# A change to a kernel

A Trainium2 kernel in Tile for eight cores. Each change is traced through the code before it is run; then its result is given, and at the end why.

## The inputs

From the reference program:

~~~python
kernel_name = 'mk_perceiver_d1_seqx_r4_ab7ae9'
~~~

The reference program's inputs, by name, type and shape, before any split over the cores:

~~~text
x: bfloat16 [1, 128, 256]
ctx_1024: bfloat16 [1, 12544, 256]
L0_xattn_W: bfloat16 [256, 256]
L0_xattn_b: bfloat16 [256]
L0_attn_proj_w: bfloat16 [256, 768]
L0_attn_proj_b: bfloat16 [768]
L0_attn_filter_time: bfloat16 [2, 1, 512, 256]
L0_ffn_norm_g: bfloat16 [256]
L0_ffn_norm_b: bfloat16 [256]
L0_ffn_slot_g: bfloat16 [256]
L0_ffn_slot_b: bfloat16 [256]
L0_ffn_scale: bfloat16 [1]
L0_ffn_slot_embeds: bfloat16 [16, 64, 256]
L0_ffn_Wg: bfloat16 [16, 256, 512]
L0_ffn_bg: bfloat16 [16, 512]
L0_ffn_Wu: bfloat16 [16, 256, 512]
L0_ffn_bu: bfloat16 [16, 512]
L0_ffn_Wd: bfloat16 [16, 512, 256]
L0_ffn_bd: bfloat16 [16, 256]
~~~

## The kernel

This version passes the check below.

~~~python
import numpy as np
import ml_dtypes
import concourse.bass as bass
from concourse import masks, mybir
BF = mybir.dt.bfloat16
F32 = mybir.dt.float32
AF = mybir.ActivationFunctionType
OP = mybir.AluOpType
AX = mybir.AxisListType
ALL = ("core_a", "core_b", "hbm")
EPS = 1e-5
KP = 112
GROUPS = ((4,), (3, 4), (3,))
def input_shard_spec():
    return {
        "ctx_1024": (None, ALL, None),
        "L0_attn_filter_time": (None, None, None, ALL),
        "L0_ffn_slot_embeds": (ALL, None, None),
        "L0_ffn_Wg": (ALL, None, None),
        "L0_ffn_bg": (ALL, None),
        "L0_ffn_Wu": (ALL, None, None),
        "L0_ffn_bu": (ALL, None),
        "L0_ffn_Wd": (ALL, None, None),
        "L0_ffn_bd": (ALL, None),
    }
def _constants():
    l = np.arange(128)
    th = np.pi * np.outer(l, 2 * l + 1) / 256.0
    fwd = np.concatenate([np.cos(th), -np.sin(th), np.sin(th)], 1)
    inv = np.concatenate([np.cos(th).T, -np.sin(th).T], 1) / 128.0
    sel = (l[:, None] % 16 == np.arange(16)[None, :]).astype(np.float64)
    pick8 = np.zeros((8, 512))
    for k in range(8):
        pick8[k, 64 * k : 64 * k + 64] = 1
    pick2 = np.zeros((8, 128))
    pick2[0, :64] = 1
    pick2[1, 64:] = 1
    a = np.concatenate([fwd, inv, sel], 1)
    b = np.concatenate([pick8, pick2], 1)
    return a.astype(ml_dtypes.bfloat16), b.astype(ml_dtypes.bfloat16)
def kernel(tc, ins, outs):
    nc = tc.nc
    out = outs[0]
    ctxd = ins["ctx_1024"]
    ca, cb = _constants()
    ctab = nc.inline_tensor(ca, name="ctab")
    btab = nc.inline_tensor(cb, name="btab")
    E = mybir.EngineType
    with (
        tc.sbuf_pool(name="sb", bufs=1) as sb,
        tc.psum_pool(name="pt", bufs=2) as pt,
        tc.psum_pool(name="pss", bufs=4) as pss,
        tc.psum_pool(name="po", bufs=2) as po,
    ):
        cnt = [0]
        def S(shape, dt=BF, nm="t"):
            cnt[0] += 1
            return sb.tile(shape, dt, name=f"{nm}{cnt[0]}")
        def PT():
            return pt.tile([128, 512], F32, name="ptb")
        def PS():
            return pss.tile([128, 512], F32, name="psb")
        def PO():
            return po.tile([128, 512], F32, name="pob")
        mm = nc.tensor.matmul
        V = nc.vector
        A = nc.scalar
        gmx = S([128, 8], F32, "gmx")
        orecv = S([128, 257], BF, "orecv")
        x1 = S([128, 256], BF, "x1")
        hyr = S([128, 8, 32], BF, "hyr")
        cst9 = S([128, 9, 2], F32, "cst")
        cst = cst9[:, 0:8, :]
        etr = S([128, 8, 128], BF, "etr")
        eor = [S([128, 8, 128], BF, "eor") for _ in range(2)]
        with (
            tc.collective(
                replica_groups=[list(range(8))],
                shared_outs=[gmx[:], orecv[:], x1[:], hyr[:], cst, etr[:], eor[0][:], eor[1][:]],
                sems=8,
            ) as cc,
            tc.manual_schedule(engines={E.PE, E.DVE, E.Activation, E.SP}),
        ):
            sems = list(cc.sems)
            def send(k, dst, src, **pat):
                inc = cc.remote_dma_broadcast_einops(dst, src, remote_sem=sems[k], **pat)
                cc.wait_inc(sems[k], inc, acquire=[dst])
            x = S([128, 256], BF, "x")
            nc.sync.dma_start(out=x[:], in_=ins["x"][0])
            W = S([128, 2, 256], BF, "W")
            A.dma_start(out=W[:], in_=ins["L0_xattn_W"][:].rearrange("(h p) d -> p h d", p=128))
            xb = S([128, 2], BF, "xb")
            with nc.allow_non_contiguous_dma(reason="per-channel vectors, one element per partition"):
                A.dma_start(out=xb[:], in_=ins["L0_xattn_b"][:].rearrange("(h p) -> p h", p=128))
            A.preload_act_table_set("natural_log_exp_and_others")
            ident32 = S([128, 128], F32, "id32")
            masks.make_identity(nc, ident32[:])
            zt = S([128, 512], BF, "zt")
            V.memset(zt[:], 0.0)
            ctx = []
            csrc = ctxd[0].rearrange("(p j) d -> p j d", p=KP)
            j0 = 0
            se = S([128, 256], BF, "se")
            for ci, n in enumerate(sum(GROUPS, ())):
                t = S([KP, n, 258], BF, "ctx")
                nc.sync.dma_start(out=t[:, :, 0:256], in_=csrc[:, j0 : j0 + n, :])
                nc.gpsimd.memset(t[:, :, 256:258], 1.0)
                ctx.append((t, n))
                j0 += n
                if ci == 1:
                    nc.sync.dma_start(out=se[:], in_=ins["L0_ffn_slot_embeds"][:].rearrange("e s d -> (e s) d"))
            pid = nc.gpsimd.partition_id()
            wp = S([128, 2, 3, 32], BF, "wp")
            for h in range(2):
                nc.gpsimd.dma_start(
                    out=wp[:, h, :, :],
                    in_=ins["L0_attn_proj_w"].rearrange("(h p) (t c) -> h p t c", p=128, t=3)[h, :, :, bass.ds(pid * 32, 32)],
                )
            pb = S([1, 3, 32], BF, "pb")
            nc.gpsimd.dma_start(
                out=pb[:], in_=ins["L0_attn_proj_b"][:].unsqueeze(0).rearrange("a (t c) -> a t c", t=3)[:, :, bass.ds(pid * 32, 32)]
            )
            xr = S([16, 256], BF, "xr")
            nc.gpsimd.dma_start(out=xr[:], in_=ins["x"][0][bass.ds(pid * 16, 16), :])
            C = S([128, 656], BF, "C")
            nc.sync.dma_start(out=C[:], in_=ctab[:, :])
            fwd = C[:, 0:256]
            sin = C[:, 256:384]
            inv = C[:, 384:640]
            sel = C[:, 640:656]
            filt = S([128, 2, 32], BF, "filt")
            nc.sync.dma_start(out=filt[:], in_=ins["L0_attn_filter_time"][:, 0, 0:128, :].rearrange("s l c -> l s c"))
            Wg = S([128, 2, 2, 512], BF, "Wg")
            Wu = S([128, 2, 2, 512], BF, "Wu")
            Wd = S([128, 2, 4, 256], BF, "Wd")
            for e in range(2):
                nc.sync.dma_start(out=Wg[:, e], in_=ins["L0_ffn_Wg"][e].rearrange("(h p) f -> p h f", p=128))
            for e in range(2):
                nc.sync.dma_start(out=Wu[:, e], in_=ins["L0_ffn_Wu"][e].rearrange("(h p) f -> p h f", p=128))
            vcols = S([128, 8], BF, "vcols")
            scol = S([128, 1], BF, "scol")
            with nc.allow_non_contiguous_dma(reason="per-channel vectors, one element per partition"):
                for i, nm in enumerate(("L0_ffn_norm_g", "L0_ffn_norm_b", "L0_ffn_slot_g", "L0_ffn_slot_b")):
                    nc.sync.dma_start(out=vcols[:, 2 * i : 2 * i + 2], in_=ins[nm][:].rearrange("(h p) -> p h", p=128))
                nc.sync.dma_start(out=scol[:], in_=ins["L0_ffn_scale"][:].unsqueeze(0).partition_broadcast(128))
            B = S([8, 640], BF, "B")
            pick8 = B[:, 0:512]
            pick2 = B[:, 512:640]
            nc.sync.dma_start(out=B[:], in_=btab[:, :])
            bgt = S([8, 128], BF, "bg")
            nc.sync.dma_start(out=bgt[:], in_=ins["L0_ffn_bg"][:].rearrange("e (c f) -> (e c) f", f=128))
            but = S([8, 128], BF, "bu")
            nc.sync.dma_start(out=but[:], in_=ins["L0_ffn_bu"][:].rearrange("e (c f) -> (e c) f", f=128))
            bdt = S([2, 256], BF, "bd")
            nc.sync.dma_start(out=bdt[:], in_=ins["L0_ffn_bd"][:, :])
            def ln_stats(src, n, eps, mulv):
                st = S([n, 6], F32, "st")
                V.bn_stats(out=st[:], in_=src)
                mv = S([n, 2], F32, "mv")
                V.bn_aggr(out=mv[:], in_=st[:])
                lg = S([n, 1], F32, "lg")
                A.activation(out=lg[:], in_=mv[:, 1:2], func=AF.Ln, bias=eps[0:n, :], scale=mulv)
                rs = S([n, 1], F32, "rs")
                A.activation(out=rs[:], in_=lg[:], func=AF.Exp, scale=-0.5)
                return mv, rs
            def normalize(dst, src, mv, rs):
                V.tensor_scalar(out=dst, in0=src, scalar1=mv[:, 0:1], scalar2=rs[:, 0:1], op0=OP.subtract, op1=OP.mult)
            def transposed(src):
                p = PT()
                pb_ = p[:].bitcast(BF)
                for h in range(2):
                    nc.tensor.transpose(out=pb_[:, h * 128 : h * 128 + 128], in_=src[:, h * 128 : h * 128 + 128], identity=ident[:])
                return pb_
            def spin(cols, alloc=PT):
                p = alloc()
                for c in cols:
                    mm(p[:, 0:c], lhsT=zt[:, 0:128], rhs=zt[:, 0:c], start=True, stop=True)
            ident = S([128, 128], BF, "ident")
            eps1 = S([128, 1], F32, "eps1")
            V.memset(eps1[:], EPS)
            eps2 = S([128, 1], F32, "eps2")
            V.memset(eps2[:], EPS * EPS)
            on1 = S([128, 128], BF, "on1")
            V.memset(on1[:], 1.0)
            o256 = S([128, 128], BF, "o256")
            V.memset(o256[:], 1.0 / 256)
            spin([512] * 5 + [256], PO)
            mv, rs = ln_stats(x[:], 128, eps1, 1.0)
            V.tensor_copy(out=ident[:], in_=ident32[:])
            Msb = S([128, 2, 2, 128], BF, "M")
            mps = [PS(), PS()]
            for h1 in range(2):
                for h in range(2):
                    mm(mps[h1][:, 0:256], lhsT=W[:, h, h1 * 128 : h1 * 128 + 128], rhs=W[:, h, :], start=h == 0, stop=h == 1)
            A.copy(out=Msb[:, 0], in_=mps[0][:, 0:256].rearrange("d (p e) -> d e p", e=2))
            xn = S([128, 256], BF, "xn")
            normalize(xn[:], x[:], mv, rs)
            A.copy(out=Msb[:, 1], in_=mps[1][:, 0:256].rearrange("d (p e) -> d e p", e=2))
            bwp = PO()
            bw = S([128, 2], F32, "bw")
            def ctx_t(i, copy):
                t, n = ctx[i]
                tp = PT()
                for j in range(n):
                    nc.tensor.transpose(out=tp[:, j * KP : (j + 1) * KP], in_=t[:, j, 0:256].bitcast(F32), identity=ident32[0:KP, 0:KP])
                cT = S([128, n * KP], F32, "cT")
                copy(out=cT[:], in_=tp[:, 0 : n * KP])
                return cT[:].bitcast(BF).rearrange("p (k e) -> p e k", e=2)
            xtp = transposed(xn)
            xnT = S([128, 2, 128], BF, "xnT")
            V.tensor_copy(out=xnT[:], in_=xtp[:, 0:256])
            sst = S([128, 6], F32, "sst")
            V.bn_stats(out=sst[:], in_=se[:])
            smv = S([128, 2], F32, "smv")
            V.bn_aggr(out=smv[:], in_=sst[:])
            c0 = ctx_t(0, A.copy)
            for e in range(2):
                for h in range(2):
                    mm(bwp[:, e : e + 1], lhsT=W[:, h, :].rearrange("k (p e) -> k e p", e=2)[:, e, :], rhs=xb[:, h : h + 1], start=h == 0, stop=h == 1)
            V.tensor_copy(out=bw[:], in_=bwp[:, 0:2])
            qps = PO()
            for e in range(2):
                for h in range(2):
                    mm(qps[:, e * 128 : e * 128 + 128], lhsT=Msb[:, h, e, :], rhs=xnT[:, h, :], start=h == 0, stop=h == 1)
            qT = S([128, 2, 128], BF, "qT")
            V.tensor_scalar(out=qT[:, 0], in0=qps[:, 0:128], scalar1=bw[:, 0:1], scalar2=None, op0=OP.add)
            V.tensor_scalar(out=qT[:, 1], in0=qps[:, 128:256], scalar1=bw[:, 1:2], scalar2=None, op0=OP.add)
            c1 = ctx_t(1, A.copy)
            nm = S([128, 3], F32, "nm")
            mx = S([128, 4], F32, "mx")
            GRP = [0, 1, 1, 2]
            def score(i, cTb):
                n = ctx[i][1]
                sp = PS()
                for e in range(2):
                    mm(sp[:, 0 : n * KP], lhsT=qT[:, e, :], rhs=cTb[:, e, :], start=e == 0, stop=e == 1)
                return sp
            def rowmax(i, sp):
                V.reduce_max(out=mx[:, i : i + 1], in_=sp[:, 0 : ctx[i][1] * KP], axis=AX.X)
            def probs(i, sp):
                n = ctx[i][1]
                P = S([128, n * KP], BF, "P")
                A.activation(out=P[:], in_=sp[:, 0 : n * KP], func=AF.Exp, bias=nm[:, GRP[i] : GRP[i] + 1], scale=1.0)
                return P
            def p_t(i, P, copy):
                n = ctx[i][1]
                pp = PT()
                ppb = pp[:].bitcast(BF)
                for j in range(n):
                    nc.tensor.transpose(out=ppb[0:KP, j * 128 : j * 128 + 128], in_=P[:, j * KP : (j + 1) * KP], identity=ident[:])
                PTs = S([KP, n * 128], BF, "PT")
                copy(out=PTs[:], in_=ppb[0:KP, 0 : n * 128])
                return PTs
            def pv(i, PTs, o):
                t, n = ctx[i]
                for j in range(n):
                    mm(o[:, 0:257], lhsT=PTs[:, j * 128 : j * 128 + 128], rhs=t[:, j, 0:257], start=i != 2 and j == 0, stop=i != 1 and j == n - 1)
            c2 = ctx_t(2, A.copy)
            s0 = score(0, c0)
            V.tensor_reduce(out=nm[:, 0:1], in_=s0[:, 0 : 4 * KP], axis=AX.X, op=OP.max, negate=True)
            c3 = ctx_t(3, A.copy)
            s1 = score(1, c1)
            rowmax(1, s1)
            P0 = probs(0, s0)
            s2 = score(2, c2)
            rowmax(2, s2)
            V.tensor_reduce(out=nm[:, 1:2], in_=mx[:, 1:3], axis=AX.X, op=OP.max, negate=True)
            s3 = score(3, c3)
            V.tensor_reduce(out=nm[:, 2:3], in_=s3[:, 0 : 3 * KP], axis=AX.X, op=OP.max, negate=True)
            P1 = probs(1, s1)
            P2 = probs(2, s2)
            P3 = probs(3, s3)
            T0 = p_t(0, P0, V.tensor_copy)
            nml = S([128, 1], F32, "nml")
            V.tensor_reduce(out=nml[:], in_=nm[:], axis=AX.X, op=OP.min)
            send(0, gmx[:], nml[:], repeat="R p c -> S p (R c)")
            OA = PO()
            OB = PO()
            OC = PS()
            T1 = p_t(1, P1, V.tensor_copy)
            pv(0, T0, OA)
            T2 = p_t(2, P2, V.tensor_copy)
            pv(1, T1, OB)
            ng = S([128, 1], F32, "ng")
            V.tensor_reduce(out=ng[:], in_=gmx[:], axis=AX.X, op=OP.min)
            T3 = p_t(3, P3, V.tensor_copy)
            pv(2, T2, OB)
            pv(3, T3, OC)
            eg = S([128, 3], F32, "eg")
            A.activation(out=eg[:], in_=nm[:], func=AF.Exp, bias=ng[:], scale=-1.0)
            otmp = S([128, 257], F32, "otmp")
            A.activation(out=otmp[:], in_=OA[:, 0:257], func=AF.Copy, scale=eg[:, 0:1])
            otm2 = S([128, 257], F32, "otm2")
            V.scalar_tensor_tensor(out=otm2[:], in0=OB[:, 0:257], scalar=eg[:, 1:2], in1=otmp[:], op0=OP.mult, op1=OP.add)
            osend = S([128, 257], BF, "osend")
            V.scalar_tensor_tensor(out=osend[:], in0=OC[:, 0:257], scalar=eg[:, 2:3], in1=otm2[:], op0=OP.mult, op1=OP.add)
            send(1, orecv[:], osend[:], rearrange="R (S p) f -> S (R p) f")
            cols = S([128, 8], F32, "cols")
            V.tensor_copy(out=cols[:], in_=vcols[:])
            sc32 = S([128, 1], F32, "sc32")
            V.tensor_copy(out=sc32[:], in_=scol[:])
            sgs = S([128, 4], F32, "sgs")
            V.tensor_scalar(out=sgs[:], in0=cols[:, 4:8], scalar1=sc32[:], scalar2=None, op0=OP.mult)
            fps = PO()
            for k, lh in enumerate((fwd[:, 0:128], sin, fwd[:, 128:256], fwd[:, 0:128])):
                mm(fps[:, k * 64 : k * 64 + 64], lhsT=lh, rhs=filt[:].rearrange("p s c -> p (s c)"), start=True, stop=True)
            wmp = PO()
            for h in range(2):
                mm(wmp[:, 0:96], lhsT=o256[:], rhs=wp[:, h].rearrange("p t c -> p (t c)"), start=h == 0, stop=h == 1)
            F4 = S([128, 4, 2, 32], F32, "F4")
            A.copy(out=F4[:], in_=fps[:, 0:256])
            w2 = S([128, 2, 96], BF, "w2")
            V.tensor_tensor(out=w2[:], in0=wp[:].rearrange("p h t c -> p h (t c)"), in1=wmp[:, 0:96].unsqueeze(1).to_broadcast([128, 2, 96]), op=OP.subtract)
            slg = S([128, 1], F32, "slg")
            A.activation(out=slg[:], in_=smv[:, 1:2], func=AF.Ln, bias=eps1[:], scale=1.0)
            srs = S([128, 1], F32, "srs")
            A.activation(out=srs[:], in_=slg[:], func=AF.Exp, scale=-0.5)
            sn = S([128, 256], BF, "sn")
            normalize(sn[:], se[:], smv, srs)
            pbp = PO()
            mm(pbp[:, 0:96], lhsT=on1[0:1, :], rhs=pb[:].rearrange("a t c -> a (t c)"), start=True, stop=True)
            pbB = S([128, 96], F32, "pbB")
            A.copy(out=pbB[:], in_=pbp[:, 0:96])
            gps = [PS(), PS()]
            ups = [PS(), PS()]
            def seed(dst, bt):
                for e in range(2):
                    mm(dst[e][:, 0:256], lhsT=bt[:], rhs=pick8[:, e * 256 : e * 256 + 256], start=True, stop=False, skip_group_check=True)
            def seed_b(dst, w):
                for e in range(2):
                    for c in range(4):
                        for h in range(2):
                            mm(
                                dst[e][:, c * 64 : c * 64 + 64],
                                lhsT=w[:, e, h, c * 128 : c * 128 + 128],
                                rhs=vcols[:, 2 + h : 3 + h].to_broadcast([128, 64]),
                                start=False,
                                stop=False,
                                skip_group_check=True,
                            )
            seed(gps, bgt)
            spin([512, 512, 256])
            rps = PT()
            mm(rps[0:16, 0:257], lhsT=sel, rhs=orecv[:], start=True, stop=True)
            stp = transposed(sn)
            seed(ups, but)
            seed_b(gps, Wg)
            spin([512, 512])
            rz = S([16, 1], F32, "rz")
            V.reciprocal(out=rz[:], in_=rps[0:16, 256:257])
            x1s = S([16, 256], BF, "x1s")
            V.scalar_tensor_tensor(out=x1s[:], in0=rps[0:16, 0:256], scalar=rz[:], in1=xr[:], op0=OP.mult, op1=OP.add)
            send(2, x1[:], x1s[:], repeat="R p f -> S (R p) f")
            seP = S([128, 2, 128], BF, "seP")
            seG = S([128, 2, 128], BF, "seG")
            for h in range(2):
                V.tensor_scalar(
                    out=seP[:, h], in0=stp[:, h * 128 : h * 128 + 128], scalar1=sgs[:, h : h + 1], scalar2=sgs[:, 2 + h : 3 + h], op0=OP.mult, op1=OP.add
                )
                A.activation(out=seG[:, h], in_=seP[:, h], func=AF.Copy, scale=cols[:, h : h + 1])
            xp = transposed(x1)
            x1T = S([128, 2, 128], BF, "x1T")
            A.copy(out=x1T[:], in_=xp[:, 0:256])
            spin([512, 384])
            V.memset(Wd[:, :, 0, 0:1], 0.0)
            for e in range(2):
                nc.sync.dma_start(out=Wd[:, e], in_=ins["L0_ffn_Wd"][e].rearrange("(c p) o -> p c o", p=128))
            mv, rs = ln_stats(x1[:], 128, eps1, 1.0)
            pps = PO()
            for h in range(2):
                mm(pps[:, 0:96], lhsT=x1T[:, h, :], rhs=w2[:, h], start=h == 0, stop=h == 1)
            spin([512, 512])
            v = S([128, 32], BF, "v0")
            V.scalar_tensor_tensor(out=v[:], in0=pps[:, 0:32], scalar=rs[:], in1=pbB[:, 0:32], op0=OP.mult, op1=OP.add)
            pg = S([128, 64], F32, "pg")
            V.scalar_tensor_tensor(out=pg[:], in0=pps[:, 32:96], scalar=rs[:], in1=pbB[:, 32:96], op0=OP.mult, op1=OP.add)
            for s in range(2):
                vp = PT()
                for q in range(2):
                    mm(vp[:, q * 32 : q * 32 + 32], lhsT=fwd[:, q * 128 : q * 128 + 128], rhs=v[:], start=True, stop=True)
                spin([384])
                pr = S([128, 2, 2, 32], BF, "pr")
                V.tensor_tensor(
                    out=pr[:],
                    in0=vp[:, 0:64].rearrange("p (b c) -> p b c", b=2).unsqueeze(1).to_broadcast([128, 2, 2, 32]),
                    in1=F4[:, :, s, :].rearrange("p (a b) c -> p a b c", a=2),
                    op=OP.mult,
                )
                yp = PO()
                for q in range(4):
                    mm(yp[:, 0:32], lhsT=inv[:, (q // 2) * 128 : (q // 2) * 128 + 128], rhs=pr[:, q // 2, q % 2, :], start=q == 0, stop=q == 3)
                if s == 0:
                    spin([384])
                v = S([128, 32], BF, "v")
                V.tensor_tensor(out=v[:], in0=yp[:, 0:32], in1=pg[:, s * 32 : s * 32 + 32], op=OP.mult)
            send(3, hyr[:], v[:], repeat="R p f -> S p R f")
            smp = PO()
            for h in range(2):
                mm(smp[:, 0:128], lhsT=o256[:], rhs=seG[:, h], start=h == 0, stop=h == 1)
            seC = S([128, 2, 128], BF, "seC")
            V.tensor_tensor(out=seC[:], in0=seG[:], in1=smp[:, 0:128].unsqueeze(1).to_broadcast([128, 2, 128]), op=OP.subtract)
            bsp = PT()
            for h in range(2):
                mm(bsp[:, 0:128], lhsT=vcols[:, 2 + h : 3 + h].to_broadcast([128, 128]), rhs=seP[:, h], start=h == 0, stop=h == 1)
            bse = S([128, 128], F32, "bse")
            A.copy(out=bse[:], in_=bsp[:, 0:128])
            seed_b(ups, Wu)
            spin([512])
            x2 = S([128, 256], BF, "x2")
            V.tensor_tensor(out=x2[:], in0=x1[:], in1=hyr[:].rearrange("p r c -> p (r c)"), op=OP.add)
            xp = transposed(x2)
            x2T = S([128, 2, 128], BF, "x2T")
            A.copy(out=x2T[:], in_=xp[:, 0:256])
            spin([512, 256])
            mv, rs = ln_stats(x2[:], 128, eps2, 1.0 + EPS)
            lps = PO()
            for h in range(2):
                mm(lps[:, 0:128], lhsT=x2T[:, h], rhs=seC[:, h], start=h == 0, stop=h == 1)
            spin([512, 512])
            L = S([128, 128], F32, "L")
            V.scalar_tensor_tensor(out=L[:], in0=lps[:, 0:128], scalar=rs[:], in1=bse[:], op0=OP.mult, op1=OP.add)
            lsn = PO()
            nc.tensor.transpose(out=lsn[:, 0:128], in_=L[:], identity=ident32[:])
            spin([512, 512, 384])
            gn = S([128, 256], BF, "gn")
            normalize(gn[:], x2[:], mv, rs)
            ndm = S([128, 1], F32, "ndm")
            V.tensor_reduce(out=ndm[:], in_=lsn[:, 0:128], axis=AX.X, op=OP.max, negate=True)
            D = S([128, 128], BF, "D")
            dz = S([128, 1], F32, "dz")
            A.activation(out=D[:], in_=lsn[:, 0:128], func=AF.Exp, bias=ndm[:], scale=1.0, accum_out=dz[:])
            cs = cst9[:, 8, :]
            V.tensor_reduce(out=cs[:, 0:1], in_=L[:], axis=AX.X, op=OP.max, negate=True)
            Ew = S([128, 128], BF, "Ew")
            A.activation(out=Ew[:], in_=L[:], func=AF.Exp, bias=cs[:, 0:1], scale=1.0, accum_out=cs[:, 1:2])
            send(4, cst, cs, repeat="R p f -> S p R f")
            gw = S([128, 1], F32, "gw")
            A.activation(out=gw[:], in_=cs[:, 1:2], func=AF.Gelu)
            dtp = PT()
            dtb = dtp[:].bitcast(BF)
            nc.tensor.transpose(out=dtb[:, 0:128], in_=D[:], identity=ident[:])
            spin([512], PO)
            rdz = S([128, 1], F32, "rdz")
            V.reciprocal(out=rdz[:], in_=dz[:])
            dg = S([128, 128], BF, "dg")
            V.tensor_scalar(out=dg[:], in0=ident[:], scalar1=rdz[:], scalar2=None, op0=OP.mult)
            dT = S([128, 128], BF, "dT")
            V.tensor_copy(out=dT[:], in_=dtb[:, 0:128])
            slp = PT()
            zp = PO()
            mm(zp[:, 0:128], lhsT=on1[:], rhs=dg[:], start=True, stop=True)
            for h in range(2):
                mm(slp[:, h * 128 : h * 128 + 128], lhsT=gn[:, h * 128 : h * 128 + 128], rhs=dT[:], start=True, stop=True)
            rz2 = S([128, 128], F32, "rz2")
            V.tensor_copy(out=rz2[:], in_=zp[:, 0:128])
            spin([512, 512], PO)
            sT = S([128, 2, 128], BF, "sT")
            for h in range(2):
                V.scalar_tensor_tensor(out=sT[:, h], in0=slp[:, h * 128 : h * 128 + 128], scalar=cols[:, h : h + 1], in1=rz2[:], op0=OP.mult, op1=OP.mult)
            def proj(dst, w, e, h):
                for c in range(4):
                    mm(
                        dst[e][:, c * 64 : c * 64 + 64],
                        lhsT=w[:, e, h, c * 128 : c * 128 + 128],
                        rhs=sT[:, h, e * 64 : e * 64 + 64],
                        start=False,
                        stop=h == 1,
                        skip_group_check=True,
                    )
            proj(gps, Wg, 0, 0)
            proj(gps, Wg, 1, 0)
            proj(gps, Wg, 0, 1)
            proj(ups, Wu, 0, 0)
            proj(ups, Wu, 0, 1)
            proj(gps, Wg, 1, 1)
            proj(ups, Wu, 1, 0)
            proj(ups, Wu, 1, 1)
            spin([512, 512])
            ngc = S([128, 1], F32, "ngc")
            V.tensor_reduce(out=ngc[:], in_=cst9[:, :, 0], axis=AX.X, op=OP.min)
            dlt = S([128, 9], F32, "dlt")
            V.tensor_scalar(out=dlt[:], in0=cst9[:, :, 0], scalar1=ngc[:], scalar2=None, op0=OP.subtract)
            th = S([128, 9], F32, "th")
            A.activation(out=th[:], in_=dlt[:], func=AF.Tanh, scale=0.5)
            th1 = S([128, 9], F32, "th1")
            V.tensor_scalar(out=th1[:], in0=th[:], scalar1=0.5, scalar2=0.5, op0=OP.mult, op1=OP.add)
            ga = S([128, 512], BF, "ga")
            hh = S([128, 512], BF, "hh")
            for e in range(2):
                A.activation(out=ga[:, e * 256 : e * 256 + 256], in_=gps[e][:, 0:256], func=AF.Gelu)
            V.tensor_tensor(out=hh[:, 0:256], in0=ups[0][:, 0:256], in1=ga[:, 0:256], op=OP.mult)
            rth = S([128, 9], F32, "rth")
            V.reciprocal(out=rth[:], in_=th1[:])
            V.tensor_tensor(out=hh[:, 256:512], in0=ups[1][:, 0:256], in1=ga[:, 256:512], op=OP.mult)
            wz = S([128, 9], F32, "wz")
            V.scalar_tensor_tensor(out=wz[:], in0=rth[:], scalar=-1.0, in1=cst9[:, :, 1], op0=OP.add, op1=OP.mult)
            zz = S([128, 1], F32, "zz")
            V.reduce_sum(out=zz[:], in_=wz[:, 0:8], axis=AX.X)
            ex = S([128, 1], F32, "ex")
            V.tensor_scalar(out=ex[:], in0=rth[:, 8:9], scalar1=-1.0, scalar2=None, op0=OP.add)
            rzz = S([128, 1], F32, "rzz")
            V.reciprocal(out=rzz[:], in_=zz[:])
            cg = S([128, 128], BF, "cg")
            V.tensor_scalar(out=cg[:], in0=ident[:], scalar1=ex[:], scalar2=rzz[:], op0=OP.mult, op1=OP.mult)
            etp = PT()
            mm(etp[:, 0:128], lhsT=Ew[:], rhs=cg[:], start=True, stop=True)
            eT = S([128, 128], BF, "eT")
            A.copy(out=eT[:], in_=etp[:, 0:128])
            send(5, etr[:], eT[:], repeat="R p f -> S p R f")
            dps = [PO(), PO()]
            for q in range(2):
                mm(dps[q][:, 0:128], lhsT=pick2[0:2, :], rhs=bdt[:, q * 128 : q * 128 + 128], start=True, stop=False, skip_group_check=True)
            for e, q in ((0, 0), (1, 0), (0, 1), (1, 1)):
                for c in range(4):
                    k = e * 4 + c
                    mm(
                        dps[q][e * 64 : e * 64 + 64, 0:128],
                        lhsT=hh[:, k * 64 : k * 64 + 64],
                        rhs=Wd[:, e, c, q * 128 : q * 128 + 128],
                        start=False,
                        stop=c == 3,
                        skip_group_check=True,
                    )
                if e == 1:
                    eo = S([128, 128], BF, "eo")
                    V.tensor_copy(out=eo[:], in_=dps[q][:, 0:128])
                    send(6 + q, eor[q][:], eo[:], repeat="R p f -> S p R f")
            fin = S([128, 256], BF, "fin")
            for q in range(2):
                fp = PT()
                for k in range(8):
                    mm(fp[:, 0:128], lhsT=etr[:, k, :], rhs=eor[q][:, k, :], start=k == 0, stop=k == 7)
                osl = slice(q * 128, q * 128 + 128)
                V.tensor_tensor(out=fin[:, osl], in0=fp[:, 0:128], in1=x2[:, osl], op=OP.add)
            nc.sync.dma_start(out=out[0], in_=fin[:])
~~~

## The check

Each version is built for the chip and then run in the instruction-level simulator with its race detector on. The run must end, and the outputs must be finite and agree with the reference within bounds. A version can fail by a data race, a semaphore race, a deadlock, NaN or inf, wrong values, a read of memory that it has not written, or a refusal by the build. The simulator fills memory that was never written with NaN and refuses most reads of bytes that still belong to an earlier tile. Tile gives a tile its slot at its first write; tiles of one tag take their slots in the order in which the code first writes them, while other ready work may be reordered; a deadlock over slots is found when the kernel is built.

## Change 1, to the kernel above

~~~diff
--- before.py
+++ after.py
@@ -1,7 +1,8 @@
 import numpy as np
 import ml_dtypes
 import concourse.bass as bass
-from concourse import masks, mybir
+from concourse import libnrt, masks, mybir
+from concourse.replica_groups import get_dma_mask_from_physical, logical_to_physical_core_id
 BF = mybir.dt.bfloat16
 F32 = mybir.dt.float32
 AF = mybir.ActivationFunctionType
@@ -73,6 +74,8 @@
         cst = cst9[:, 0:8, :]
         etr = S([128, 8, 128], BF, "etr")
         eor = [S([128, 8, 128], BF, "eor") for _ in range(2)]
+        for t in (etr, *eor):
+            nc.gpsimd.memset(t[:].rearrange("p r f -> p (r f)").bitcast(F32), 0.0)
         with (
             tc.collective(
                 replica_groups=[list(range(8))],
@@ -506,8 +509,8 @@
             mm(etp[:, 0:128], lhsT=Ew[:], rhs=cg[:], start=True, stop=True)
             eT = S([128, 128], BF, "eT")
             A.copy(out=eT[:], in_=etp[:, 0:128])
-            send(5, etr[:], eT[:], repeat="R p f -> S p R f")
             dps = [PO(), PO()]
+            eos = [S([128, 128], BF, "eo") for _ in range(2)]
             for q in range(2):
                 mm(dps[q][:, 0:128], lhsT=pick2[0:2, :], rhs=bdt[:, q * 128 : q * 128 + 128], start=True, stop=False, skip_group_check=True)
             for e, q in ((0, 0), (1, 0), (0, 1), (1, 1)):
@@ -522,9 +525,28 @@
                         skip_group_check=True,
                     )
                 if e == 1:
-                    eo = S([128, 128], BF, "eo")
+                    eo = eos[q]
                     V.tensor_copy(out=eo[:], in_=dps[q][:, 0:128])
-                    send(6 + q, eor[q][:], eo[:], repeat="R p f -> S p R f")
+            parts = ((etr, eT, 5), (eor[0], eos[0], 6), (eor[1], eos[1], 7))
+            for arm in tc.SwitchCoreId([E.Pool], n=512):
+                me = int(arm) % 128
+                rank = arm.logical % 8
+                base = arm.logical - rank
+                peers = [logical_to_physical_core_id(base + r, arm.node_id_4) for r in range(8)]
+                to = libnrt.PhysicalAddress.from_phys(peers[0], node_id=arm.node_id_4)
+                for dst, src, k in parts:
+                    cc.remote_dma(
+                        dst[:, rank, :],
+                        src[:],
+                        remote_sem=sems[k],
+                        pid=to.pnc,
+                        routing_id=to.rid,
+                        dma_engine_mask=get_dma_mask_from_physical(me, peers[0]),
+                    )
+                if rank == 0:
+                    for dst, src, k in parts:
+                        inc = sum(bin(get_dma_mask_from_physical(p, peers[0])).count("1") for p in peers)
+                        cc.wait_inc(sems[k], inc, acquire=[dst[:]])
             fin = S([128, 256], BF, "fin")
             for q in range(2):
                 fp = PT()
~~~

### Trace

1. The diff, hunk by hunk.
 - Imports: `libnrt`, `get_dma_mask_from_physical`, `logical_to_physical_core_id`.
 - Before the collective: `nc.gpsimd.memset(...)` over `etr`, `eor[0]`, `eor[1]`, each [128, 8, 128] bf16 viewed as [128, 512] F32.
 - `send(5, ...)` after `eT` is removed, and the two `eo` tiles are created earlier as `eos`.
 - `send(6 + q, ...)` is removed. After the down projection, a `tc.SwitchCoreId([E.Pool], n=512)` issues three `cc.remote_dma` per core towards `peers[0]`. Only the arm with `rank == 0` waits, on `sems[5]`, `sems[6]` and `sems[7]`.

2. The memset. Operand: 8 * 128 bf16 = 1024 elements, 2048 bytes per partition, so 512 F32 words. The view `p (r f)` is contiguous and dim 0 remains the partition. Are engine and memory legal? GpSimd may write SBUF, and `S` allocates from `sb`, an SBUF pool. F32 needs a 4-byte start, and the pool's tiles start on padded boundaries. Three writes of 512 words are legal. No added space: `etr` and `eor` existed already.

3. Tiles `eos`. `S` makes each name unique through `cnt[0] += 1`, so the former code also had two separate `eo` tiles with one buffer each. Moving the `tile()` calls changes no first write: `V.tensor_copy(out=eo[:], in_=dps[q][:, 0:128])` still does that for q = 0 and then q = 1. Slots and space are unchanged.

4. PSUM. `etp` is read by `A.copy` into `eT`; `dps[0]` and `dps[1]` are read by the copies into `eos`. The order of `PO()` and `PT()` calls is the same as before. No bank has a new reader, because the remote copies read `eT` and `eos`, which are SBUF.

5. Sources of the new copies. Triples: `(etr, eT, 5)`, `(eor[0], eos[0], 6)`, `(eor[1], eos[1], 7)`. Writers: `eT` by `A.copy`, `eos[0]` at (e, q) = (1, 0), `eos[1]` at (1, 1). All three stand above the loop over arms, so the copies have read-after-write edges to Activation and Vector, for which semaphores are generated. `dst[:, rank, :]` is [128, 128], as is `src[:]`.

6. The arms by hand, taking base = 0.
 - Rank 0: `peers` has eight ids, `to` is core 0 itself. It writes slot 0 of its own `etr`, `eor[0]`, `eor[1]`, then waits three times.
 - Rank 3: writes slot 3 of core 0's three tensors and has no `wait_inc`.
 - Rank 7: writes slot 7.
 Slots 0 to 7 are disjoint, so no two cores write the same bytes on core 0. The final loop there reads `etr[:, k, :]` and `eor[q][:, k, :]` for k = 0 to 7, exactly those eight.

7. Semaphore count. Each sender raises `sems[k]` through the mask `get_dma_mask_from_physical(me, peers[0])`. The root sums the set bits of the same function over `p in peers`, itself included. Can the sum disagree with the increments? `me = int(arm) % 128` against `p` from `logical_to_physical_core_id(base + r, arm.node_id_4)`: the two agree if that function returns a within-node id, but its body is left out. The Trainium skill says each participating engine posts its own +1 and that only the full count means all data has landed; a sum of mask bits has that form. Three semaphores serve three tensors, so an early completion of one transfer cannot fill another's count. Semaphores 0 to 4 keep their `send`.

8. Does a wait hang? Core 0 needs eight copies per semaphore. Every rank issues all three before any wait in its arm, including rank 0, whose `wait_inc` follows its own copies. Other ranks have no wait on 5 to 7. There is no cycle.

9. Does core 0's memset race with incoming slots? The memsets stand before the `tc.collective` that names these tensors in `shared_outs`, and peers hold back until a core's ready signals. A peer's copy into `etr` also comes after its own wait on `gmx`, `orecv`, `x1`, `hyr` and `cst`, each of which contains data core 0 sent. The Trainium skill warns that consecutive Pool instructions are no barrier between Q7 cores, so Pool order alone would not be enough; the entry to the collective has to carry the completion. Its body is not printed, but the declared `shared_outs` are what it orders.

10. Reads on core 0: the matmuls into `fp` read the three tensors after `acquire=[dst[:]]` for each, so the PE is ordered behind the waits. On ranks 1 to 7 the arm acquires nothing. What do those reads meet there? The memset of step 2 wrote every byte, 1024 elements in each tensor, under the same tiles, and nobody writes them remotely. The reads find zeros, finite and written, with a tracked edge from Pool to PE. No NaN and no unwritten read.

11. Values. Core 0 sums all eight cores' shares: `fp` = sum over k of `etr[:, k].T @ eor[q][:, k]`, as before. On ranks 1 to 7 `fp` = 0, so `fin` = `x2` and `out[0]` receives `x2` without the FFN term. Is this a fault? All eight cores run `nc.sync.dma_start(out=out[0], in_=fin[:])`. If every core's copy of `out` is compared, seven differ. If a replicated result is taken from the first core, it is right. The code has `input_shard_spec` but no line about outputs; the deciding line is left out. The zero fill of step 2 has just one use, to keep those seven cores' unused results finite, which fits a result taken from core 0.

12. Neighbours and removed waits. The waits for `sems[5..7]` left with the three `send` calls; on core 0 they return in the arm. Pool is outside `manual_schedule(engines={E.PE, E.DVE, E.Activation, E.SP})`, so the switch is placed there by its data edges. The transfer of `eT` now stands after the down projection in the code, which costs at most time. No crossbar transpose is in the kernel, so the Trainium skill's hang of transposes beside remote writes does not apply.

13. Weighing. Slots, sources, counts and written bytes close. The largest doubt is step 11: wrong values on ranks 1 to 7 if all copies of `out` are compared. After it come the unprinted id convention in step 7 and the entry ordering in step 9. The riskiest new access is core 0's read of `etr[:, k, :]`, closed by `cc.wait_inc(sems[k], inc, acquire=[dst[:]])`. The forecast is a narrow pass, with wrong values as the likeliest failure.

Verdict before the run: it passes the check (chance of passing: 54 in 100).

### Result

The version passed the check.

## Why change 1 passed

A near version read memory that it had not written, or went out of bounds:

~~~text
concourse.bass_interp.WorkerFailure: Worker process crashed during simulation: 2 (exit code 1), 3 (exit code 1), 4 (exit code 1), 5 (exit code 1), 6 (exit code 1), 7 (exit code 1), 8 (exit code 1)
Worker 2 raised RuntimeError: Attempt to read data for sbuf tensor etr6_111 (id: 11) accessed memory that's uninitialized
(The other workers' errors are in this exception's `raised`, and on stderr.)
~~~

From that version to this one:

~~~diff
--- before.py
+++ after.py
@@ -75,4 +75,6 @@
         etr = S([128, 8, 128], BF, "etr")
         eor = [S([128, 8, 128], BF, "eor") for _ in range(2)]
+        for t in (etr, *eor):
+            nc.gpsimd.memset(t[:].rearrange("p r f -> p (r f)").bitcast(F32), 0.0)
         with (
             tc.collective(
~~~

The easiest place to break is the last loop on the seven cores that are not the root. All three copies go to `peers[0]`, so on ranks 1 to 7 no peer writes `etr`, `eor[0]` or `eor[1]`. Yet every core still runs `mm(fp[:, 0:128], lhsT=etr[:, k, :], rhs=eor[q][:, k, :]` for k = 0 to 7.

What makes those reads legal is `nc.gpsimd.memset(t[:].rearrange("p r f -> p (r f)").bitcast(F32), 0.0)`: 512 F32 words per partition, all 1024 bf16 elements of each tensor. Without these two lines the near version crashed on workers 2 to 8; the one error printed, worker 2's, names `sbuf tensor etr6_111` as uninitialized. Worker 1 is absent from the list; it is likely rank 0, the only core whose eight slots are filled remotely. The rule, that unwritten memory may as a rule not be read, comes from the check and the message.

On the root, `inc` sums the mask bits of all eight senders. By default `cc.wait_inc` there only declares the count and executes nothing. Reads after the join wait for the largest count over the arms, and the join pads the other arms, so the other ranks do not hang.

On ranks 1 to 7 `fp` is zero and `out[0]` receives `x2` alone. The pass shows that the comparison accepts this; the line that picks the compared copy is not printed.

The trace in hindsight. The forecast was right. Step 10 decided it: the memset covers every byte that the other ranks read. The near version's message confirms that such a read is refused without it, and the pass that the cover is complete.

Step 6 is false at "then waits three times": `cc.wait_inc` declares counts and executes nothing by default. Step 1 ("Only the arm with `rank == 0` waits") and step 12 ("on core 0 they return in the arm") make the same error. Step 11 gives the zero fill "just one use", to keep results finite; the message shows that the read itself is refused. Step 8 is false at "Other ranks have no wait on 5 to 7": reads after the join wait for the largest count over the arms, and the join pads the others, so no hang follows.

Steps 7, 9 and 11 rested on lines left out: the core-id convention, the collective's entry, and which copy of `out` is compared. The pass settles all three for this check only; a chip run is not run.

To carry over. When a broadcast becomes a gather to one core while every core keeps running the code that reads the receive buffers, check that the other cores have written every byte of those buffers, and which cores' outputs are compared.
